# Splitting the last token tile's gate, square and transpose into two halves so the final down projection can start earlier

A Trainium2 kernel in raw Bass, reviewed for correctness before it was run.

## The reference

~~~python
import numpy as np
import jax
import jax.numpy as jnp
def _softmax(x, axis=-1):
    return jax.nn.softmax(x, axis=axis)
def _gelu(x):
    return jax.nn.gelu(x, approximate=True)
def _silu(x):
    return jax.nn.silu(x)
def _sigmoid(x):
    return jax.nn.sigmoid(x)
def _layernorm(x, axis=-1, eps=1e-05):
    m = jnp.mean(x, axis=axis, keepdims=True)
    v = jnp.var(x, axis=axis, keepdims=True)
    return (x - m) / jnp.sqrt(v + eps)
def _scatter_add(tgt, idx, src, axis=0):
    return tgt.at[idx].add(src)
def _segment_sum(src, seg, n):
    return jax.ops.segment_sum(src, seg, n)
kernel_name = 'mk_prb_d1_jaxref_r8_69f707'
def setup_inputs(seed: int=0):
    np.random.seed(seed)
    _w = jnp.asarray
    def _L0_attn_setup():
        import jax, jax.numpy as jnp
        import numpy as np
        B, S, D = (8, 256, 128)
        EPS = 1e-07
        def _loc_weights(steps):
            idx = jnp.arange(steps)
            location = jnp.abs(idx[None, :] - idx[:, None]).astype(jnp.float32)
            lw = 1.0 / (location + EPS) * (location != 0).astype(jnp.float32)
            return lw
        key = jax.random.key(seed)
        kx, kw = jax.random.split(key)
        x = jax.random.normal(kx, (B, S, D), dtype=jnp.float32)
        limit = float(np.sqrt(6.0 / (D + D)))
        W = jax.random.uniform(kw, (D, D), dtype=jnp.float32, minval=-limit, maxval=limit)
        b = jnp.zeros((D,), dtype=jnp.float32)
        return {'x': x, 'W': W, 'b': b}
    _L0_attn_in = _L0_attn_setup()
    def _L0_ffn_setup():
        import jax, jax.numpy as jnp
        import numpy as np
        BS, SLEN, DIM = (1, 256, 128)
        NUM_EXPERTS, TOP_K = (8, 2)
        HID = 176
        def _masked_grouped_mm(x, w, onehot):
            g = jnp.einsum('tk,gnk->tgn', x, w, preferred_element_type=jnp.float32)
            return jnp.einsum('tgn,tg->tn', g, onehot)
        def moe_forward(x, gate_w, expert_bias, w_up, w_down, shared_w_up, shared_w_down):
            bs, slen, dim = x.shape
            xf = x.reshape(-1, dim)
            scores = jax.nn.sigmoid((xf @ gate_w.T).astype(jnp.float32))
            biased = scores + expert_bias
            _, sel = jax.lax.top_k(biased, TOP_K)
            top_scores = jnp.take_along_axis(scores, sel, axis=-1)
            flat_sel = sel.reshape(-1)
            counts = jnp.bincount(flat_sel, length=NUM_EXPERTS)
            order = jnp.argsort(flat_sel, stable=True)
            scores_sorted = top_scores.reshape(-1)[order]
            token_ids = order // TOP_K
            routed_in = (xf[token_ids] * scores_sorted[:, None]).astype(x.dtype)
            seg = jnp.repeat(jnp.arange(NUM_EXPERTS), counts, total_repeat_length=flat_sel.shape[0])
            onehot = jax.nn.one_hot(seg, NUM_EXPERTS, dtype=jnp.float32)
            h = _masked_grouped_mm(routed_in.astype(jnp.bfloat16), w_up.astype(jnp.bfloat16), onehot)
            h = jnp.square(jax.nn.relu(h.astype(jnp.bfloat16)))
            routed_out = _masked_grouped_mm(h.astype(jnp.bfloat16), w_down.astype(jnp.bfloat16), onehot)
            routed_out = routed_out.astype(jnp.bfloat16).astype(x.dtype)
            hs = jnp.square(jax.nn.relu(xf @ shared_w_up.T))
            shared_out = hs @ shared_w_down.T
            combined = jnp.zeros((flat_sel.shape[0], dim), routed_out.dtype).at[order].set(routed_out)
            out = combined.reshape(-1, TOP_K, dim).sum(axis=1) + shared_out
            return out.reshape(bs, slen, dim)
        key = jax.random.key(seed)
        k = jax.random.split(key, 6)
        s = 0.02
        return {'x': jax.random.normal(k[0], (BS, SLEN, DIM), jnp.float32), 'gate_w': jax.random.normal(k[1], (NUM_EXPERTS, DIM), jnp.float32) * s, 'expert_bias': jnp.zeros((NUM_EXPERTS,), jnp.float32), 'w_up': jax.random.normal(k[2], (NUM_EXPERTS, HID, DIM), jnp.float32) * s, 'w_down': jax.random.normal(k[3], (NUM_EXPERTS, DIM, HID), jnp.float32) * s, 'shared_w_up': jax.random.normal(k[4], (HID, DIM), jnp.float32) * s, 'shared_w_down': jax.random.normal(k[5], (DIM, HID), jnp.float32) * s}
    _L0_ffn_in = _L0_ffn_setup()
    _d = {'L0_attn_x': _L0_attn_in['x'], 'L0_attn_W': _L0_attn_in['W'], 'L0_attn_b': _L0_attn_in['b'], 'L0_ffn_gate_w': _L0_ffn_in['gate_w'], 'L0_ffn_expert_bias': _L0_ffn_in['expert_bias'], 'L0_ffn_w_up': _L0_ffn_in['w_up'], 'L0_ffn_w_down': _L0_ffn_in['w_down'], 'L0_ffn_shared_w_up': _L0_ffn_in['shared_w_up'], 'L0_ffn_shared_w_down': _L0_ffn_in['shared_w_down']}
    _x0 = _d['L0_attn_x']
    _d['L0_attn_x'] = jax.random.normal(jax.random.fold_in(jax.random.key(seed), 1), (16, 256, 128), dtype=_x0.dtype)
    del _x0
    return _d
def reference(L0_attn_x, L0_attn_W, L0_attn_b, L0_ffn_gate_w, L0_ffn_expert_bias, L0_ffn_w_up, L0_ffn_w_down, L0_ffn_shared_w_up, L0_ffn_shared_w_down):
    def _L0_attn_ref(x, W, b):
        import jax, jax.numpy as jnp
        import numpy as np
        B, S, D = (8, 256, 128)
        EPS = 1e-07
        def _loc_weights(steps):
            idx = jnp.arange(steps)
            location = jnp.abs(idx[None, :] - idx[:, None]).astype(jnp.float32)
            lw = 1.0 / (location + EPS) * (location != 0).astype(jnp.float32)
            return lw
        steps = x.shape[1]
        x_tran = jnp.matmul(x, W) + b
        weights = jnp.einsum('bsd,btd->bst', x_tran, x)
        lw = _loc_weights(steps)
        weights = jnp.exp(jnp.tanh(weights * lw))
        off_diag = 1.0 - jnp.eye(steps, dtype=weights.dtype)
        weights = weights * off_diag
        weights = weights / (jnp.sum(weights, axis=-1, keepdims=True) + EPS)
        return jnp.matmul(weights, x)
    def _L0_ffn_ref(x, gate_w, expert_bias, w_up, w_down, shared_w_up, shared_w_down):
        import jax, jax.numpy as jnp
        import numpy as np
        BS, SLEN, DIM = (1, 256, 128)
        NUM_EXPERTS, TOP_K = (8, 2)
        HID = 176
        def _masked_grouped_mm(x, w, onehot):
            g = jnp.einsum('tk,gnk->tgn', x, w, preferred_element_type=jnp.float32)
            return jnp.einsum('tgn,tg->tn', g, onehot)
        def moe_forward(x, gate_w, expert_bias, w_up, w_down, shared_w_up, shared_w_down):
            bs, slen, dim = x.shape
            xf = x.reshape(-1, dim)
            scores = jax.nn.sigmoid((xf @ gate_w.T).astype(jnp.float32))
            biased = scores + expert_bias
            _, sel = jax.lax.top_k(biased, TOP_K)
            top_scores = jnp.take_along_axis(scores, sel, axis=-1)
            flat_sel = sel.reshape(-1)
            counts = jnp.bincount(flat_sel, length=NUM_EXPERTS)
            order = jnp.argsort(flat_sel, stable=True)
            scores_sorted = top_scores.reshape(-1)[order]
            token_ids = order // TOP_K
            routed_in = (xf[token_ids] * scores_sorted[:, None]).astype(x.dtype)
            seg = jnp.repeat(jnp.arange(NUM_EXPERTS), counts, total_repeat_length=flat_sel.shape[0])
            onehot = jax.nn.one_hot(seg, NUM_EXPERTS, dtype=jnp.float32)
            h = _masked_grouped_mm(routed_in.astype(jnp.bfloat16), w_up.astype(jnp.bfloat16), onehot)
            h = jnp.square(jax.nn.relu(h.astype(jnp.bfloat16)))
            routed_out = _masked_grouped_mm(h.astype(jnp.bfloat16), w_down.astype(jnp.bfloat16), onehot)
            routed_out = routed_out.astype(jnp.bfloat16).astype(x.dtype)
            hs = jnp.square(jax.nn.relu(xf @ shared_w_up.T))
            shared_out = hs @ shared_w_down.T
            combined = jnp.zeros((flat_sel.shape[0], dim), routed_out.dtype).at[order].set(routed_out)
            out = combined.reshape(-1, TOP_K, dim).sum(axis=1) + shared_out
            return out.reshape(bs, slen, dim)
        return moe_forward(x, gate_w, expert_bias, w_up, w_down, shared_w_up, shared_w_down)
    x = L0_attn_x
    xn = _layernorm(x, axis=-1)
    x = x + _L0_attn_ref(xn, L0_attn_W, L0_attn_b) + _L0_ffn_ref(xn, L0_ffn_gate_w, L0_ffn_expert_bias, L0_ffn_w_up, L0_ffn_w_down, L0_ffn_shared_w_up, L0_ffn_shared_w_down)
    return x
_drawn_inputs = setup_inputs
def setup_inputs(seed=0):
    import zlib
    import numpy as np
    out = dict(_drawn_inputs(seed))
    spreads = {'L0_attn_b': (0.0, 0.8), 'L0_ffn_expert_bias': (0.0, 0.8)}
    factors = {'L0_ffn_gate_w': 8.0,
     'L0_ffn_w_up': 8.0,
     'L0_ffn_w_down': 8.0,
     'L0_ffn_shared_w_up': 3.717,
     'L0_ffn_shared_w_down': 3.457}
    for name, (base, spread) in spreads.items():
        noise = np.random.default_rng([zlib.crc32(name.encode()), seed]).standard_normal(out[name].shape)
        drawn = base * np.exp(spread * noise) if base else spread * noise
        out[name] = jnp.asarray(drawn.astype(out[name].dtype))
    for name, factor in factors.items():
        out[name] = (out[name] * factor).astype(out[name].dtype)
    return out
~~~

## The kernel before

This version passed the check below.

~~~python
from contextlib import ExitStack
import concourse.bass as bass
from concourse import mybir
ALU = mybir.AluOpType
ACT = mybir.ActivationFunctionType
F32 = mybir.dt.float32
BF16 = mybir.dt.bfloat16
I32 = mybir.dt.int32
U32 = mybir.dt.uint32
P = 128
D = 128
S = 256
E = 8
HID = 176
TAIL = HID - P
NH = E * HID
KT = NH // P
Q = 2
TILES = 4
CH = TILES * P
LN_EPS = 1e-5
ATT_EPS = 1e-7
W_AT, GATE_AT, B_AT, EB_AT, EARLY = 0, D, D + 32, D + 33, D + 33 + E
SUP_AT, SDOWN_AT, STAIL_AT, LATE = 0, 192, 192 + D, 192 + D + D
def moe_attention_kernel(nc, x, early, late, up, down, out):
    NCH = x.shape[0]
    with ExitStack() as ctx:
        def sb(name, shape, dt=F32):
            return ctx.enter_context(nc.sbuf_tensor(name, shape, dt))
        def ps(name, shape, dt=F32):
            return ctx.enter_context(nc.psum_tensor(name, shape, dt))
        def sem(name):
            return ctx.enter_context(nc.semaphore(name))
        early_sb = sb("early_sb", [P, EARLY])
        late_sb = sb("late_sb", [P, LATE])
        up_raw = sb("up_raw", [P, NH])
        down_raw = sb("down_raw", [P, KT, D])
        upT = sb("upT", [P, NH], BF16)
        downT = sb("downT", [P, KT, D], BF16)
        W_sb = early_sb[:, W_AT:W_AT + D]
        gateT = early_sb[:, GATE_AT:GATE_AT + 32]
        b_sb = early_sb[:, B_AT:B_AT + 1]
        ebias = early_sb[:, EB_AT:EB_AT + E]
        supT = late_sb[:, SUP_AT:SUP_AT + 192]
        sdown_main = late_sb[:, SDOWN_AT:SDOWN_AT + D]
        sdown_tail = late_sb[:, STAIL_AT:STAIL_AT + D]
        ident = sb("ident", [P, P])
        dist_i = sb("dist_i", [P, 3 * P], I32)
        dist = sb("dist", [P, 3 * P])
        inv_dist = sb("inv_dist", [P, 3 * P])
        decay = sb("decay", [P, 4 * P])
        iota_i = sb("iota_i", [P, E], I32)
        iota_e = sb("iota_e", [P, E])
        minus_half = sb("minus_half", [P, TILES])
        x_sb = sb("x_sb", [P, NCH, TILES, D])
        stats = sb("stats", [P, TILES, 6])
        meanvar = sb("meanvar", [P, 2, TILES, 2])
        var_eps = sb("var_eps", [P, TILES])
        rstd = sb("rstd", [P, 2, TILES])
        xn = sb("xn", [P, NCH, TILES, D + 2])
        xnT = sb("xnT", [P, 4, CH])
        xnTb = sb("xnTb", [P, 4, CH], BF16)
        projT = sb("projT", [P, 2, CH])
        weighted = sb("weighted", [P, 2, Q, 2 * S])
        probs = sb("probs", [P, 2, Q, 2 * S])
        rowsum = sb("rowsum", [P, Q, 2])
        rownorm = sb("rownorm", [P, Q, 2])
        resid = sb("resid", [P, 2, TILES, D])
        final = sb("final", [P, NCH, TILES, D])
        expneg = sb("expneg", [P, P])
        onep = sb("onep", [P, TILES, E])
        scores = sb("scores", [P, TILES, E])
        biased = sb("biased", [P, TILES, E])
        top8 = sb("top8", [P, TILES, E])
        top8_at = sb("top8_at", [P, TILES, E], U32)
        match = sb("match", [P, 2, TILES, E])
        chosen = sb("chosen", [P, TILES, E])
        gates = sb("gates", [P, 2, TILES, E])
        gated = sb("gated", [P, TILES, NH], BF16)
        hidden = sb("hidden", [P, TILES, NH], BF16)
        hiddenT = sb("hiddenT", [P, 2, TILES, KT, P], BF16)
        srelu = sb("srelu", [P, 2, CH + S])
        shidden = sb("shidden", [P, 2, CH + S])
        h_ps = ps("h_ps", [P, 3 * CH])
        dots_ps = ps("dots", [P, CH])
        small = ps("small", [P, CH])
        side = ps("side", [P, CH])
        out_ps = ps("out_ps", [P, 2 * CH])
        x_loaded = [sem(f"x_loaded{c}") for c in range(NCH)]
        early_loaded, late_loaded = sem("early_loaded"), sem("late_loaded")
        up_loaded, down_loaded = sem("up_loaded"), sem("down_loaded")
        up_cast, down_cast = sem("up_cast"), sem("down_cast")
        ident_step, ident_made = sem("ident_step"), sem("ident_made")
        iotas_made, ones_set, halves_set = sem("iotas_made"), sem("ones_set"), sem("halves_set")
        iota_e_made, decay_step, inverse_made, decay_made = (
            sem("iota_e_made"), sem("decay_step"), sem("inverse_made"), sem("decay_made"))
        stats_step, stats_ready, rstd_step, rstd_ready, xn_ready = (
            sem("stats_step"), sem("stats_ready"), sem("rstd_step"), sem("rstd_ready"), sem("xn_ready"))
        first_xn_ready, match_ready, gate_step = sem("first_xn_ready"), sem("match_ready"), sem("gate_step")
        xT_made, xT_taken, xTb_ready = sem("xT_made"), sem("xT_taken"), sem("xTb_ready")
        logits_made, logits_taken = sem("logits_made"), sem("logits_taken")
        expT_made, expT_taken = sem("expT_made"), sem("expT_taken")
        proj_made, proj_taken = sem("proj_made"), sem("proj_taken")
        dots_made, dots_taken = sem("dots_made"), sem("dots_taken")
        tanh_done, exp_done, masked = sem("tanh_done"), sem("exp_done"), sem("masked")
        attn_made, attn_step, attn_taken = sem("attn_made"), sem("attn_step"), sem("attn_taken")
        topk_step, gates_ready = sem("topk_step"), sem("gates_ready")
        h_made, h_taken, squared = sem("h_made"), sem("h_taken"), sem("squared")
        hT_loaded = [[sem(f"hT_loaded{par}{t}") for t in range(TILES)] for par in range(2)]
        sup_made, sup_taken, sup_squared = sem("sup_made"), sem("sup_taken"), sem("sup_squared")
        out_made, final_ready, stored = sem("out_made"), sem("final_ready"), sem("stored")
        WARM = 12
        def wait(engine, s, value):
            if value > 0:
                engine.wait_ge(s, value)
        def proj_bank(c):
            return small if c else side
        LAST = NCH - 1
        def shared_bank(c):
            if c == 0:
                return out_ps[:, 0:CH]
            return (small if c == LAST else side)[:, :]
        def dots_bank(c, q):
            return out_ps[:, CH:2 * CH] if c == 0 and q == 1 else dots_ps[:, :]
        def out_bank(c, h):
            if c < LAST:
                return out_ps[:, h * CH:h * CH + 2 * P]
            return (dots_ps if h else small)[:, 0:2 * P]
        def out_at(c, t):
            return out_bank(c, t // 2)[:, (t % 2) * P:(t % 2 + 1) * P]
        def hT_count(c):
            return 16 * (c // 2 + 1)
        block = ctx.enter_context(nc.Block())
        @block.sync
        def _(sp):
            def load_x(c):
                sp.dma_start(x_sb[:, c, :, :].rearrange("p t d -> p (t d)"), x[c, :, :]).then_inc(x_loaded[c], 16)
            def turn(c, t):
                sp.wait_ge(squared, TILES * c + t + 1)
                wait(sp, out_made, TILES * (c - 2) + t + 1)
                sp.dma_start_transpose(hiddenT[:, c % 2, t, :, :], hidden[:, t, :]).then_inc(hT_loaded[c % 2][t], 16)
            def store_last(h):
                sp.wait_ge(final_ready, LAST + h + 1)
                sp.dma_start(out[LAST, :, 2 * h * D:(2 * h + 2) * D],
                             final[:, LAST, 2 * h:2 * h + 2, :].rearrange("p t d -> p (t d)")).then_inc(stored, 16)
            def store(c):
                sp.wait_ge(final_ready, c + 1)
                sp.dma_start(out[c, :, :], final[:, c, :, :].rearrange("p t d -> p (t d)")).then_inc(stored, 16)
            sp.dma_start(x_sb[:, 0, 0:2, :].rearrange("p t d -> p (t d)"), x[0, :, 0:2 * D]).then_inc(x_loaded[0], 16)
            load_x(1)
            sp.dma_start(late_sb[:, :], late).then_inc(late_loaded, 16)
            for c in range(2, NCH):
                load_x(c)
            for k in range(1, NCH):
                turn(k - 1, 0)
                turn(k - 1, 1)
                turn(k - 1, 2)
                if k >= 2:
                    store(k - 2)
                turn(k - 1, 3)
            for t in range(TILES):
                turn(LAST, t)
            store(LAST - 1)
            store_last(0)
            store_last(1)
            sp.wait_ge(stored, 16 * (NCH + 1))
        @block.gpsimd
        def _(pool):
            g = nc.gpsimd
            g.iota(dist_i[:, 0:2 * P], pattern=[[1, 2 * P]], base=0, channel_multiplier=-1).then_inc(iotas_made, 1)
            g.iota(dist_i[:, 2 * P:3 * P], pattern=[[1, P]], base=-P, channel_multiplier=-1).then_inc(iotas_made, 1)
            g.memset(ident[:, :], 0.0).then_inc(ident_step, 1)
            pool.wait_ge(ident_step, 1)
            g.affine_select(out=ident[:, :], in_=ident[:, :], compare_op=ALU.not_equal, fill=1.0, base=0,
                            pattern=[[-1, P]], channel_multiplier=1).then_inc(ident_made, 1)
            g.memset(minus_half[:, :], -0.5).then_inc(halves_set, 1)
            g.iota(iota_i[:, :], pattern=[[1, E]], base=0, channel_multiplier=0).then_inc(iotas_made, 1)
            def rsqrt(c):
                wait(pool, rstd_ready, c)
                pool.wait_ge(stats_ready, c + 1)
                g.tensor_scalar(var_eps[:, :], meanvar[:, c % 2, :, 1], LN_EPS, None, ALU.add).then_inc(rstd_step, 1)
                pool.wait_ge(rstd_step, c + 1)
                if c == 0:
                    pool.wait_ge(halves_set, 1)
                if c == 2:
                    pool.wait_ge(first_xn_ready, TILES)
                g.tensor_tensor(rstd[:, c % 2, :], var_eps[:, :], minus_half[:, :], ALU.pow).then_inc(rstd_ready, 1)
            def normalize(c, at=0, to=TILES):
                pool.wait_ge(rstd_ready, c + 1)
                for t in range(at, to):
                    g.tensor_scalar(xn[:, c, t, 0:D], x_sb[:, c, t, :], meanvar[:, c % 2, t, 0:1],
                                    rstd[:, c % 2, t:t + 1], ALU.subtract, ALU.mult).then_inc(xn_ready, 1)
            def make_gates(c):
                pool.wait_ge(match_ready, c + 1)
                g.tensor_tensor(chosen[:, :, :], match[:, 0, :, :], match[:, 1, :, :], ALU.add).then_inc(gate_step, 1)
                pool.wait_ge(gate_step, c + 1)
                wait(pool, h_taken, TILES * (c - 1))
                g.tensor_tensor(gates[:, c % 2, :, :], chosen[:, :, :], scores[:, :, :], ALU.mult
                                ).then_inc(gates_ready, 1)
            def finish_decay():
                pool.wait_ge(inverse_made, 3)
                for at in (3, 0):
                    g.affine_select(out=decay[:, at * P:(at + 1) * P], in_=decay[:, 0:P],
                                    compare_op=ALU.not_equal, fill=0.0, base=0, pattern=[[-1, P]],
                                    channel_multiplier=1).then_inc(decay_made, 1)
            def narrow(c):
                pool.wait_ge(xT_taken, c + 1)
                wait(pool, h_made, TILES * (c - 3))
                g.tensor_copy(xnTb[:, c % 4, :], xnT[:, c % 4, :]).then_inc(xTb_ready, 1)
            def mask(c, q):
                pool.wait_ge(exp_done, Q * c + q + 1)
                own = probs[:, c % 2, q, :].rearrange("p (n s) -> p n s", s=P)[:, 0:4:3, :]
                g.affine_select(out=own, in_=own, compare_op=ALU.not_equal, fill=0.0, base=0,
                                pattern=[[0, 2], [-1, P]], channel_multiplier=1).then_inc(masked, 1)
            def square_shared(c, part):
                pool.wait_ge(sup_taken, 2 * c + part + 1)
                wait(pool, out_made, TILES * (c - 1))
                cols = slice(0, CH) if part == 0 else slice(CH, CH + S)
                g.tensor_tensor(shidden[:, c % 2, cols], srelu[:, c % 2, cols], srelu[:, c % 2, cols], ALU.mult
                                ).then_inc(sup_squared, 1)
            def cast_down():
                pool.wait_ge(down_loaded, 16)
                g.tensor_copy(downT[:, :, :], down_raw[:, :, :]).then_inc(down_cast, 1)
            rsqrt(0)
            g.memset(xn[:, :, :, D:D + 2], 1.0).then_inc(ones_set, 1)
            narrow(0)
            rsqrt(1)
            finish_decay()
            normalize(1, 0, 2)
            make_gates(0)
            normalize(1, 2, TILES)
            for k in range(0, NCH + 1):
                f, c, n = k, k - 1, k + 2
                if c >= 0:
                    if k + 1 < NCH:
                        rsqrt(k + 1)
                        normalize(k + 1)
                    square_shared(c, 0)
                if 1 <= f < NCH:
                    make_gates(f)
                if f < NCH:
                    mask(f, 0)
                if c >= 0:
                    square_shared(c, 1)
                if f < NCH:
                    mask(f, 1)
                if k == 0:
                    cast_down()
                if k + 1 < NCH:
                    narrow(k + 1)
        @block.scalar
        def _(act):
            a = nc.scalar
            act.dma_start(x_sb[:, 0, 2:4, :].rearrange("p t d -> p (t d)"), x[0, :, 2 * D:4 * D]).then_inc(x_loaded[0], 16)
            act.dma_start(early_sb[:, :], early).then_inc(early_loaded, 16)
            act.dma_start(up_raw[:, :], up).then_inc(up_loaded, 16)
            act.dma_start(down_raw[:, :, :].rearrange("p k d -> p (k d)"), down).then_inc(down_loaded, 16)
            def cast_up():
                act.wait_ge(up_loaded, 16)
                a.activation(upT[:, :], up_raw[:, :], ACT.Copy).then_inc(up_cast, 1)
            def take_xT(c):
                act.wait_ge(xT_made, c + 1)
                wait(act, sup_made, 2 * (c - 3))
                wait(act, dots_made, Q * (c - 3))
                wait(act, xTb_ready, c - 3)
                a.activation(xnT[:, c % 4, :], small[:, :], ACT.Copy).then_inc(xT_taken, 1)
            def exp_logits(c):
                act.wait_ge(logits_made, c + 1)
                wait(act, expT_made, c)
                a.activation(expneg[:, :], small[:, 0:P], ACT.Exp, scale=-1.0).then_inc(logits_taken, 1)
            def take_proj(c):
                act.wait_ge(proj_made, c + 1)
                wait(act, dots_made, Q * (c - 1))
                a.activation(projT[:, c % 2, :], proj_bank(c)[:, :], ACT.Identity, bias=b_sb).then_inc(proj_taken, 1)
            def take_tanh(c, q):
                act.wait_ge(dots_taken, Q * c + q + 1)
                a.activation(weighted[:, c % 2, q, :], weighted[:, c % 2, q, :], ACT.Tanh).then_inc(tanh_done, 1)
            def take_exp(c, q):
                act.wait_ge(tanh_done, Q * c + q + 1)
                wait(act, attn_made, Q * (c - 2) + q + 1)
                a.activation(probs[:, c % 2, q, :], weighted[:, c % 2, q, :], ACT.Exp).then_inc(exp_done, 1)
            def relu_shared(c, part):
                act.wait_ge(sup_made, 2 * c + part + 1)
                wait(act, sup_squared, 2 * (c - 1))
                n = CH if part == 0 else S
                a.activation(srelu[:, c % 2, part * CH:part * CH + n], shared_bank(c)[:, 0:n], ACT.Relu).then_inc(sup_taken, 1)
            def square(c, t):
                act.wait_ge(h_taken, TILES * c + t + 1)
                if c >= 1:
                    act.wait_ge(hT_loaded[(c - 1) % 2][t], hT_count(c - 1))
                a.activation(hidden[:, t, :], gated[:, t, :], ACT.Square).then_inc(squared, 1)
            take_xT(0)
            exp_logits(0)
            act.wait_ge(early_loaded, 16)
            take_proj(0)
            cast_up()
            for k in range(0, NCH):
                f, c = k, k - 1
                if f >= 1:
                    exp_logits(f)
                    square(c, 0)
                    square(c, 1)
                    take_proj(f)
                if f >= 2:
                    relu_shared(c, 0)
                if f >= 1:
                    square(c, 2)
                take_tanh(f, 0)
                take_exp(f, 0)
                if f == 0:
                    relu_shared(0, 0)
                if f >= 2:
                    relu_shared(c, 1)
                if f + 1 < NCH:
                    take_xT(f + 1)
                if f >= 1:
                    square(c, 3)
                take_tanh(f, 1)
                take_exp(f, 1)
                if f == 0:
                    relu_shared(0, 1)
            relu_shared(NCH - 1, 0)
            square(NCH - 1, 0)
            square(NCH - 1, 1)
            relu_shared(NCH - 1, 1)
            square(NCH - 1, 2)
            square(NCH - 1, 3)
        @block.vector
        def _(dve):
            v = nc.vector
            def decay_distance():
                dve.wait_ge(iotas_made, 2)
                v.scalar_tensor_tensor(out=dist[:, :], in0=dist_i[:, :], scalar=-1.0, in1=dist_i[:, :],
                                       op0=ALU.mult, op1=ALU.max).then_inc(decay_step, 1)
                dve.wait_ge(decay_step, 1)
                v.tensor_scalar(inv_dist[:, :], dist[:, :], ATT_EPS, None, ALU.add).then_inc(decay_step, 1)
                dve.wait_ge(decay_step, 2)
            def decay_inverse(at, to):
                v.reciprocal(decay[:, at * P:to * P], inv_dist[:, at * P:to * P]).then_inc(inverse_made, 1)
            def expert_numbers():
                dve.wait_ge(iotas_made, 3)
                v.tensor_copy(iota_e[:, :], iota_i[:, :]).then_inc(iota_e_made, 1)
            def norm_stats(c):
                dve.wait_ge(x_loaded[c], 32 if c == 0 else 16)
                for t in range(TILES):
                    v.bn_stats(stats[:, t, :], x_sb[:, c, t, :]).then_inc(stats_step, 1)
                dve.wait_ge(stats_step, TILES * (c + 1))
                for t in range(TILES):
                    last = v.bn_aggr(meanvar[:, c % 2, t, :], stats[:, t, :])
                last.then_inc(stats_ready, 1)
            def normalize_first():
                dve.wait_ge(rstd_ready, 1)
                for t in range(TILES):
                    v.tensor_scalar(xn[:, 0, t, 0:D], x_sb[:, 0, t, :], meanvar[:, 0, t, 0:1],
                                    rstd[:, 0, t:t + 1], ALU.subtract, ALU.mult).then_inc(first_xn_ready, 1)
            K = 10
            def then(c, k):
                dve.wait_ge(topk_step, K * c + k)
            def route_scores(c):
                dve.wait_ge(expT_made, c + 1)
                v.tensor_scalar(onep[:, :, :], small[:, 0:P].rearrange("p (t e) -> p t e", t=TILES)[:, :, 0:E],
                                1.0, None, ALU.add).then_inc(expT_taken, 1)
                dve.wait_ge(expT_taken, c + 1)
                wait(dve, gates_ready, c)
                v.reciprocal(scores[:, :, :], onep[:, :, :]).then_inc(topk_step, 1)
                if c == 0:
                    dve.wait_ge(early_loaded, 16)
                then(c, 1)
                bias = ebias.rearrange("p (a e) -> p a e", a=1).to_broadcast([P, TILES, E])
                v.tensor_tensor(biased[:, :, :], scores[:, :, :], bias, ALU.add).then_inc(topk_step, 1)
            def route_top(c):
                then(c, 2)
                for t in range(TILES):
                    v.max(top8[:, t, :], biased[:, t, :]).then_inc(topk_step, 1)
            def route_index(c):
                then(c, 6)
                for t in range(TILES):
                    v.max_index(top8_at[:, t, :], top8[:, t, :], biased[:, t, :]).then_inc(topk_step, 1)
            def route_match(c):
                if c == 0:
                    dve.wait_ge(iota_e_made, 1)
                then(c, 10)
                wait(dve, gate_step, c)
                experts = iota_e[:, :].rearrange("p (t e) -> p t e", t=1).to_broadcast([P, TILES, E])
                for j in range(2):
                    last = v.tensor_tensor(match[:, j, :, :], experts,
                                           top8_at[:, :, j:j + 1].to_broadcast([P, TILES, E]), ALU.is_equal)
                last.then_inc(match_ready, 1)
            def weigh(c, q):
                if c == 0 and q == 0:
                    dve.wait_ge(decay_made, 2)
                dve.wait_ge(dots_made, Q * c + q + 1)
                wait(dve, exp_done, Q * (c - 2) + q + 1)
                v.tensor_tensor(weighted[:, c % 2, q, :], dots_bank(c, q), decay[:, :], ALU.mult
                                ).then_inc(dots_taken, 1)
            def gate(c, t):
                dve.wait_ge(h_made, TILES * c + t + 1)
                if t == 0:
                    dve.wait_ge(gates_ready, c + 1)
                wait(dve, squared, TILES * (c - 1) + t + 1)
                share = gates[:, c % 2, t, :].rearrange("p (e a) -> p e a", a=1).to_broadcast([P, E, HID])
                v.scalar_tensor_tensor(out=gated[:, t, :].rearrange("p (e h) -> p e h", e=E),
                                       in0=h_ps[:, 0:NH].rearrange("p (e h) -> p e h", e=E), scalar=0.0, in1=share,
                                       op0=ALU.max, op1=ALU.mult).then_inc(h_taken, 1)
            def attend(c, q):
                dve.wait_ge(attn_made, Q * c + q + 1)
                sums = side[:, 0:2 * (D + 1)].rearrange("p (t n) -> p t n", t=2)[:, :, D]
                v.tensor_scalar(rowsum[:, q, :], sums, ATT_EPS, None, ALU.add).then_inc(attn_step, 1)
                dve.wait_ge(attn_step, 2 * (Q * c + q) + 1)
                v.reciprocal(rownorm[:, q, :], rowsum[:, q, :]).then_inc(attn_step, 1)
                dve.wait_ge(attn_step, 2 * (Q * c + q) + 2)
                for t in range(2):
                    last = v.scalar_tensor_tensor(
                        out=resid[:, c % 2, 2 * q + t, :], in0=side[:, t * (D + 1):t * (D + 1) + D],
                        scalar=rownorm[:, q, t:t + 1], in1=x_sb[:, c, 2 * q + t, :],
                        op0=ALU.mult, op1=ALU.add)
                last.then_inc(attn_taken, 1)
            def finish_last(h):
                dve.wait_ge(out_made, TILES * LAST + 2 * h + 2)
                dve.wait_ge(attn_taken, Q * NCH)
                v.tensor_tensor(final[:, LAST, 2 * h:2 * h + 2, :],
                                out_bank(LAST, h).rearrange("p (t d) -> p t d", t=2),
                                resid[:, LAST % 2, 2 * h:2 * h + 2, :], ALU.add).then_inc(final_ready, 1)
            def finish(c):
                dve.wait_ge(out_made, TILES * (c + 1))
                dve.wait_ge(attn_taken, Q * (c + 1))
                v.tensor_tensor(final[:, c, :, :].rearrange("p (h t) d -> p h (t d)", h=2),
                                out_ps[:, :].rearrange("p (h n) -> p h n", h=2)[:, :, 0:2 * P],
                                resid[:, c % 2, :, :].rearrange("p (h t) d -> p h (t d)", h=2), ALU.add
                                ).then_inc(final_ready, 1)
            decay_distance()
            decay_inverse(0, 1)
            norm_stats(0)
            decay_inverse(1, 2)
            normalize_first()
            norm_stats(1)
            decay_inverse(2, 3)
            expert_numbers()
            for k in range(0, NCH):
                f, c, o, g = k, k - 1, k - 2, k + 1
                mid = c >= 0
                if c >= 1:
                    gate(c, 0)
                if 2 <= g < NCH:
                    norm_stats(g)
                if mid:
                    attend(c, 0)
                if c >= 1:
                    gate(c, 1)
                route_scores(f)
                if mid:
                    attend(c, 1)
                route_top(f)
                if mid:
                    gate(c, 2)
                route_index(f)
                route_match(f)
                weigh(f, 0)
                if mid:
                    gate(c, 3)
                if f == 0:
                    gate(0, 0)
                weigh(f, 1)
                if f == 0:
                    gate(0, 1)
                if o >= 0:
                    finish(o)
            gate(LAST, 0)
            attend(LAST, 0)
            gate(LAST, 1)
            gate(LAST, 2)
            attend(LAST, 1)
            gate(LAST, 3)
            finish(LAST - 1)
            finish_last(0)
            finish_last(1)
        @block.tensor
        def _(pe):
            t_ = nc.tensor
            def transpose_x(c):
                if c == 0:
                    pe.wait_ge(ident_made, 1)
                wait(pe, expT_taken if c == 1 else proj_taken, c)
                for t in range(TILES):
                    if c == 0:
                        pe.wait_ge(first_xn_ready, t + 1)
                    else:
                        pe.wait_ge(xn_ready, TILES * (c - 1) + t + 1)
                    last = t_.transpose(small[:, t * P:(t + 1) * P], xn[:, c, t, 0:D], ident[:, :])
                last.then_inc(xT_made, 1)
            def logits(c):
                if c == 0:
                    pe.wait_ge(early_loaded, 16)
                pe.wait_ge(xT_taken, c + 1)
                for t in range(TILES):
                    last = t_.matmul(small[32 * t:32 * t + 32, 0:P], gateT, xnT[:, c % 4, t * P:(t + 1) * P],
                                     start=True, stop=True)
                last.then_inc(logits_made, 1)
            def transpose_exp(c):
                pe.wait_ge(logits_taken, c + 1)
                t_.transpose(small[:, 0:P], expneg[:, :], ident[:, :]).then_inc(expT_made, 1)
            def project(c):
                if c > 0:
                    pe.wait_ge(expT_taken, c + 1)
                t_.matmul(proj_bank(c)[:, :], W_sb, xnT[:, c % 4, :], start=True, stop=True).then_inc(proj_made, 1)
            def dots(c, q):
                pe.wait_ge(proj_taken, c + 1)
                if c > 0 or q == 0:
                    wait(pe, dots_taken, Q * c + q)
                for k in range(2):
                    at = q * S + k * P
                    last = t_.matmul(dots_bank(c, q)[:, k * S:(k + 1) * S], xnT[:, c % 4, at:at + P],
                                     projT[:, c % 2, q * S:(q + 1) * S], start=True, stop=True)
                last.then_inc(dots_made, 1)
            def attend(c, q):
                pe.wait_ge(masked, Q * c + q + 1)
                if c == 0 and q == 0:
                    pe.wait_ge(ones_set, 1)
                if q == 0:
                    if c == 1:
                        pe.wait_ge(attn_taken, Q)
                    else:
                        pe.wait_ge(sup_taken if c else proj_taken, 2 * c if c else 1)
                else:
                    pe.wait_ge(attn_taken, Q * c + 1)
                for t in range(2):
                    for k in range(2):
                        last = t_.matmul(side[:, t * (D + 1):(t + 1) * (D + 1)],
                                         probs[:, c % 2, q, k * S + t * P:k * S + (t + 1) * P],
                                         xn[:, c, 2 * q + k, 0:D + 1], start=(k == 0), stop=(k == 1))
                last.then_inc(attn_made, 1)
            def shared_main(c):
                if c == 0:
                    pe.wait_ge(late_loaded, 16)
                if c == LAST:
                    pe.wait_ge(proj_taken, c + 1)
                elif c > 0:
                    pe.wait_ge(attn_taken, Q * (c + 1))
                t_.matmul(shared_bank(c), supT[:, 0:P], xnT[:, c % 4, :], start=True, stop=True).then_inc(sup_made, 1)
            def shared_tail(c):
                pe.wait_ge(sup_taken, 2 * c + 1)
                for h in range(2):
                    last = t_.matmul(shared_bank(c)[64 * h:64 * h + 64, 0:S], supT[:, P:P + 64],
                                     xnT[:, c % 4, h * S:(h + 1) * S], start=True, stop=True)
                last.then_inc(sup_made, 1)
            def up_tile(c, t):
                if c == 0 and t == 0:
                    pe.wait_ge(up_cast, 1)
                if t == 0:
                    pe.wait_ge(xTb_ready, c + 1)
                wait(pe, h_taken, TILES * c + t)
                for at in range(0, NH, CH):
                    to = min(at + CH, NH)
                    last = t_.matmul(h_ps[:, at:to], xnTb[:, c % 4, t * P:(t + 1) * P], upT[:, at:to],
                                     start=True, stop=True)
                last.then_inc(h_made, 1)
            def shared_down(c):
                pe.wait_ge(sup_squared, 2 * (c + 1))
                if c < LAST:
                    wait(pe, final_ready, c)
                    wait(pe, dots_taken, Q if c == 0 else 0)
                else:
                    pe.wait_ge(dots_taken, Q * (c + 1))
                    pe.wait_ge(proj_taken, c + 1)
                for i in range(2):
                    for h in range(2):
                        rows = slice(64 * h, 64 * h + 64)
                        t_.matmul(out_at(c, 2 * h + i), shidden[rows, c % 2, CH + i * P:CH + (i + 1) * P],
                                  sdown_tail[rows, :], start=(i == 0), stop=False, skip_group_check=True)
                for t in range(TILES):
                    t_.matmul(out_at(c, t), shidden[:, c % 2, t * P:(t + 1) * P], sdown_main,
                              start=False, stop=False, skip_group_check=True)
            def down_tile(c, t):
                if c == 0 and t == 0:
                    pe.wait_ge(down_cast, 1)
                pe.wait_ge(hT_loaded[c % 2][t], hT_count(c))
                for j in range(KT):
                    last = t_.matmul(out_at(c, t), hiddenT[:, c % 2, t, j, :], downT[:, j, :],
                                     start=False, stop=(j == KT - 1), skip_group_check=True)
                last.then_inc(out_made, 1)
            def warm_up():
                pe.wait_ge(ident_made, 1)
                for _ in range(WARM):
                    t_.matmul(out_ps[:, 0:P], ident[:, :], ident[:, :], start=True, stop=True)
            warm_up()
            transpose_x(0)
            logits(0)
            project(0)
            transpose_exp(0)
            dots(0, 0)
            dots(0, 1)
            up_tile(0, 0)
            shared_main(0)
            up_tile(0, 1)
            transpose_x(1)
            for k in range(1, NCH):
                f, c, o = k, k - 1, k - 2
                back = o >= 0
                if c >= 1:
                    up_tile(c, 0)
                attend(c, 0)
                logits(f)
                if back:
                    shared_down(o)
                if c == 0:
                    shared_tail(0)
                else:
                    up_tile(c, 1)
                if back:
                    down_tile(o, 0)
                transpose_exp(f)
                attend(c, 1)
                if back:
                    down_tile(o, 1)
                up_tile(c, 2)
                project(f)
                if c >= 1:
                    shared_main(c)
                dots(f, 0)
                up_tile(c, 3)
                if back:
                    down_tile(o, 2)
                if c >= 1:
                    shared_tail(c)
                if f + 1 < NCH:
                    transpose_x(f + 1)
                dots(f, 1)
                if back:
                    down_tile(o, 3)
            c, o = LAST, LAST - 1
            up_tile(c, 0)
            shared_main(c)
            attend(c, 0)
            up_tile(c, 1)
            shared_down(o)
            shared_tail(c)
            up_tile(c, 2)
            attend(c, 1)
            down_tile(o, 0)
            up_tile(c, 3)
            for t in range(1, TILES):
                down_tile(o, t)
            shared_down(c)
            for t in range(TILES):
                down_tile(c, t)
def kernel(**inputs):
    import numpy as _np
    import concourse.bacc as _bacc
    from concourse import mybir as _mybir
    from concourse.bass_utils import run_bass_kernel_spmd as _run
    get = {n: _np.asarray(a) for n, a in inputs.items()}
    f32 = _np.float32
    x = get["L0_attn_x"]
    NB = x.shape[0]
    NCH = NB // Q
    x_in = x.reshape(NCH, Q, 2, P, D).transpose(0, 3, 1, 2, 4).reshape(NCH, P, TILES * D)
    early = _np.zeros((P, EARLY), f32)
    early[:, W_AT:W_AT + D] = get["L0_attn_W"]
    early[:, GATE_AT:GATE_AT + E] = get["L0_ffn_gate_w"].T
    early[:, B_AT] = get["L0_attn_b"]
    early[:, EB_AT:EB_AT + E] = get["L0_ffn_expert_bias"][None, :]
    late = _np.zeros((P, LATE), f32)
    late[:, SUP_AT:SUP_AT + HID] = get["L0_ffn_shared_w_up"].T
    sdown = get["L0_ffn_shared_w_down"].T
    late[:, SDOWN_AT:SDOWN_AT + D] = sdown[0:P]
    late[0:TAIL, STAIL_AT:STAIL_AT + D] = sdown[P:HID]
    late[64:64 + TAIL, STAIL_AT:STAIL_AT + D] = sdown[P:HID]
    up = get["L0_ffn_w_up"].reshape(NH, D).T
    down = get["L0_ffn_w_down"].transpose(0, 2, 1).reshape(KT, P, D).transpose(1, 0, 2).reshape(P, KT * D)
    nc = _bacc.Bacc("TRN2", target_bir_lowering=False, num_devices=1)
    arrays, args = {}, []
    for name, a in (("x", x_in), ("early", early), ("late", late), ("up", up), ("down", down)):
        a = _np.ascontiguousarray(a)
        arrays[f"in_{name}"] = a
        args.append(nc.dram_tensor(f"in_{name}", a.shape, _mybir.dt.from_np(a.dtype), kind="ExternalInput").ap())
    args.append(nc.dram_tensor("out_y", (NCH, P, TILES * D), _mybir.dt.float32, kind="ExternalOutput").ap())
    moe_attention_kernel(nc, *args)
    r = _run(nc, [arrays], core_ids=[0])
    y = r.results[0]["out_y"].reshape(NCH, P, Q, 2, D).transpose(0, 2, 3, 1, 4)
    return _np.ascontiguousarray(y.reshape(NB, S, D))
~~~

## The change

The end of the kernel is a serial chain for the last tile: gate on VectorE, square on ScalarE, transpose DMA, then eleven down-projection matmuls. The change splits that chain for tile 3 of the last chunk. VectorE and ScalarE each handle 704 columns at a time, and SP transposes five 128-column blocks as soon as the first half is squared and the other six once the second half is. TensorE starts on the first five blocks and waits again before block five, so the second half's work overlaps the first half's transpose and matmuls.

~~~diff
--- before.py
+++ after.py
@@ -105,12 +105,15 @@
         tanh_done, exp_done, masked = sem("tanh_done"), sem("exp_done"), sem("masked")
         attn_made, attn_step, attn_taken = sem("attn_made"), sem("attn_step"), sem("attn_taken")
         topk_step, gates_ready = sem("topk_step"), sem("gates_ready")
         h_made, h_taken, squared = sem("h_made"), sem("h_taken"), sem("squared")
+        half_taken, half_squared = sem("half_taken"), sem("half_squared")
         hT_loaded = [[sem(f"hT_loaded{par}{t}") for t in range(TILES)] for par in range(2)]
         sup_made, sup_taken, sup_squared = sem("sup_made"), sem("sup_taken"), sem("sup_squared")
         out_made, final_ready, stored = sem("out_made"), sem("final_ready"), sem("stored")
         WARM = 12
+        HALF = NH // 2
+        CUT = 5
         def wait(engine, s, value):
             if value > 0:
                 engine.wait_ge(s, value)
         def proj_bank(c):
@@ -138,8 +141,16 @@
             def turn(c, t):
                 sp.wait_ge(squared, TILES * c + t + 1)
                 wait(sp, out_made, TILES * (c - 2) + t + 1)
                 sp.dma_start_transpose(hiddenT[:, c % 2, t, :, :], hidden[:, t, :]).then_inc(hT_loaded[c % 2][t], 16)
+            def turn_last():
+                par, t = LAST % 2, TILES - 1
+                sp.wait_ge(half_squared, 1)
+                sp.wait_ge(out_made, TILES * (LAST - 1))
+                sp.dma_start_transpose(hiddenT[:, par, t, 0:CUT, :], hidden[:, t, 0:CUT * P]).then_inc(hT_loaded[par][t], 16)
+                sp.wait_ge(squared, TILES * NCH)
+                sp.dma_start_transpose(hiddenT[:, par, t, CUT:KT, :], hidden[:, t, CUT * P:NH]
+                                       ).then_inc(hT_loaded[par][t], 16)
             def store_last(h):
                 sp.wait_ge(final_ready, LAST + h + 1)
                 sp.dma_start(out[LAST, :, 2 * h * D:(2 * h + 2) * D],
                              final[:, LAST, 2 * h:2 * h + 2, :].rearrange("p t d -> p (t d)")).then_inc(stored, 16)
@@ -157,10 +168,11 @@
                 turn(k - 1, 2)
                 if k >= 2:
                     store(k - 2)
                 turn(k - 1, 3)
-            for t in range(TILES):
+            for t in range(TILES - 1):
                 turn(LAST, t)
+            turn_last()
             store(LAST - 1)
             store_last(0)
             store_last(1)
             sp.wait_ge(stored, 16 * (NCH + 1))
@@ -283,8 +295,15 @@
                 act.wait_ge(sup_made, 2 * c + part + 1)
                 wait(act, sup_squared, 2 * (c - 1))
                 n = CH if part == 0 else S
                 a.activation(srelu[:, c % 2, part * CH:part * CH + n], shared_bank(c)[:, 0:n], ACT.Relu).then_inc(sup_taken, 1)
+            def square_last():
+                par, t = LAST % 2, TILES - 1
+                act.wait_ge(hT_loaded[1 - par][t], hT_count(LAST - 1))
+                act.wait_ge(half_taken, 1)
+                a.activation(hidden[:, t, 0:HALF], gated[:, t, 0:HALF], ACT.Square).then_inc(half_squared, 1)
+                act.wait_ge(h_taken, TILES * NCH)
+                a.activation(hidden[:, t, HALF:NH], gated[:, t, HALF:NH], ACT.Square).then_inc(squared, 1)
             def square(c, t):
                 act.wait_ge(h_taken, TILES * c + t + 1)
                 if c >= 1:
                     act.wait_ge(hT_loaded[(c - 1) % 2][t], hT_count(c - 1))
@@ -323,9 +342,9 @@
             square(NCH - 1, 0)
             square(NCH - 1, 1)
             relu_shared(NCH - 1, 1)
             square(NCH - 1, 2)
-            square(NCH - 1, 3)
+            square_last()
         @block.vector
         def _(dve):
             v = nc.vector
             def decay_distance():
@@ -401,8 +420,20 @@
                 share = gates[:, c % 2, t, :].rearrange("p (e a) -> p e a", a=1).to_broadcast([P, E, HID])
                 v.scalar_tensor_tensor(out=gated[:, t, :].rearrange("p (e h) -> p e h", e=E),
                                        in0=h_ps[:, 0:NH].rearrange("p (e h) -> p e h", e=E), scalar=0.0, in1=share,
                                        op0=ALU.max, op1=ALU.mult).then_inc(h_taken, 1)
+            def gate_last():
+                t = TILES - 1
+                dve.wait_ge(h_made, TILES * NCH)
+                dve.wait_ge(squared, TILES * LAST)
+                for half in range(2):
+                    cols = slice(half * HALF, (half + 1) * HALF)
+                    share = gates[:, LAST % 2, t, half * E // 2:(half + 1) * E // 2].rearrange(
+                        "p (e a) -> p e a", a=1).to_broadcast([P, E // 2, HID])
+                    v.scalar_tensor_tensor(out=gated[:, t, cols].rearrange("p (e h) -> p e h", e=E // 2),
+                                           in0=h_ps[:, cols].rearrange("p (e h) -> p e h", e=E // 2), scalar=0.0,
+                                           in1=share, op0=ALU.max, op1=ALU.mult
+                                           ).then_inc(h_taken if half else half_taken, 1)
             def attend(c, q):
                 dve.wait_ge(attn_made, Q * c + q + 1)
                 sums = side[:, 0:2 * (D + 1)].rearrange("p (t n) -> p t n", t=2)[:, :, D]
                 v.tensor_scalar(rowsum[:, q, :], sums, ATT_EPS, None, ALU.add).then_inc(attn_step, 1)
@@ -469,9 +500,9 @@
             attend(LAST, 0)
             gate(LAST, 1)
             gate(LAST, 2)
             attend(LAST, 1)
-            gate(LAST, 3)
+            gate_last()
             finish(LAST - 1)
             finish_last(0)
             finish_last(1)
         @block.tensor
@@ -574,8 +605,10 @@
                 if c == 0 and t == 0:
                     pe.wait_ge(down_cast, 1)
                 pe.wait_ge(hT_loaded[c % 2][t], hT_count(c))
                 for j in range(KT):
+                    if c == LAST and t == TILES - 1 and j == CUT:
+                        pe.wait_ge(hT_loaded[c % 2][t], hT_count(c) + 16)
                     last = t_.matmul(out_at(c, t), hiddenT[:, c % 2, t, j, :], downT[:, j, :],
                                      start=False, stop=(j == KT - 1), skip_group_check=True)
                 last.then_inc(out_made, 1)
             def warm_up():
~~~

## The check

The check is the build for the chip, then a run in the instruction-level simulator with its race detector on. The run must end, and the outputs must be finite and agree with the reference within bounds. The ways it can end:

A. it passes
B. a data race: two accesses to the same memory (SBUF, PSUM or DRAM) that nothing orders, a PSUM bank conflict among them
C. a semaphore race: a wait that different increments can meet, or an increment or clear that is not ordered with a wait and can change what the wait sees
D. deadlock or hang: instructions wait on each other for ever, whether the build finds the cycle, the simulator stops, or the run times out
E. NaN or inf turns up in an output or on the way
F. wrong values: finite, but they differ from the reference by more than the check allows
G. a read of memory that was never written or still holds another tile's data, or an access out of bounds
H. the build refuses the kernel: no space, an operand or instruction that the hardware rules do not allow, or a check of the builder such as low-precision accumulation
I. the chip stops the program with an error

## The review, before the run

Constants: `NCH` = 8, `LAST` = 7, `NH` = 1408, `KT` = 11, `HALF` = 704 and `CUT*P` = 640. The last chunk has parity 1.

**Gate halves (VectorE).** `gate_last` waits `h_made` ≥ 32 and `squared` ≥ 28, the values `gate(7, 3)` used. The gate slices are experts 0:4 and 4:8, and 4 × 176 = 704, so the shapes match. `h_ps` gets no later matmul, so there is no bank conflict. `h_taken` still ends at 32 and `half_taken` reaches 1. Safe.

**Square halves (ScalarE).** The first half waits `hT_loaded[0][3]` ≥ `hT_count(6)` = 64, so the chunk 6 transpose has finished reading `hidden[:, 3]`. It then waits `half_taken`. The second half waits `h_taken` ≥ 32. VectorE writes columns 704:1408 of `gated` while ScalarE reads 0:704, which is disjoint. Safe.

**Transpose sources and destinations.** The first DMA reads `hidden` columns 0:640, inside the first half. ScalarE meanwhile writes 704:1408, which is disjoint. The second DMA reads 640:1408 after both `half_squared` and `squared` ≥ 32. Blocks 0:5 and 5:11 are disjoint, and their offsets stay 32-byte aligned. `out_made` ≥ 24 is the old guard for reusing `hiddenT[:, 1, 3]`. Both transposes come from SP, so they form one transposing stream. Safe.

**Progress.** No new wait depends on work queued behind it. `down_tile(7, 3)` needs 64 and then 80 on `hT_loaded[1][3]`, and the increments total 16 × 5 = 80. No deadlock.

**Accumulation.** The extra TensorE wait at `j == CUT` falls inside an open group. Flags and order of the sums are unchanged, so the numbers are too.

**The transpose semaphore, which deserves the least trust.** Chunks 1, 3 and 5 bring `hT_loaded[1][3]` to 48. Both new DMAs then add 16 to it:

- `hiddenT[:, par, t, 0:CUT, :]` … `.then_inc(hT_loaded[par][t], 16)`
- `hiddenT[:, par, t, CUT:KT, :]` … `.then_inc(hT_loaded[par][t], 16)`

Between the two, SP waits only `squared` ≥ 32, which follows ScalarE's second half. Nothing waits for the first DMA to land, so both can be in flight together. The overlap is likely: about 700 elements on ScalarE take under a microsecond, while a DMA has a fixed cost near two microseconds.

TensorE waits `pe.wait_ge(hT_loaded[c % 2][t], hT_count(c))`, which is ≥ 64, and reads blocks 0 to 4. That wait should mean that the first DMA has landed. But 48 + 16 can be made of increments from both DMAs, for example 10 from the first and 6 from the second. The Trainium skill's page on DMA bandwidth and descriptors says that completion is not FIFO per issuing engine. It warns of this very case and asks for one semaphore per in-flight transfer. The second wait, for 80, needs every increment and is sound.

Before the change this could not occur. `turn(c, t)` waits `out_made` of chunk c−2, so TensorE had passed its wait before the next DMA on that semaphore was issued. The separate `x_loaded[c]` and per-parity, per-tile `hT_loaded` semaphores show the same discipline. `x_loaded[0]` and `stored` do collect several DMAs, but each is waited for only at its full total.

A detector that does not order two DMAs of one queue should report this wait. It might instead report the unordered read of `hiddenT` blocks 0:5 as a data race. If it treats the SP queue as FIFO, the kernel passes. A separate semaphore for the second transpose would cure it.

Chances: A 17%, B 7%, C 71%, D 1%, E 0.5%, F 1%, G 0.5%, H 1.5%, I 0.5%.

Forecast: C

## The result

The version failed with a semaphore race.

~~~text
SemaphoreRace: PE (I-2193) waits for semaphore $162 hT_loaded13 >= 64, which can be met by SP (I-160) (incremented it to 64) and also by SP (I-162) (incremented it to 80): on hardware the wait may pass after either.
~~~

## The repair

A later version passed the same check. Against the failing version:

~~~diff
--- before.py
+++ after.py
@@ -106,7 +106,7 @@
         attn_made, attn_step, attn_taken = sem("attn_made"), sem("attn_step"), sem("attn_taken")
         topk_step, gates_ready = sem("topk_step"), sem("gates_ready")
         h_made, h_taken, squared = sem("h_made"), sem("h_taken"), sem("squared")
-        half_taken, half_squared = sem("half_taken"), sem("half_squared")
+        half_taken, half_squared, rest_turned = sem("half_taken"), sem("half_squared"), sem("rest_turned")
         hT_loaded = [[sem(f"hT_loaded{par}{t}") for t in range(TILES)] for par in range(2)]
         sup_made, sup_taken, sup_squared = sem("sup_made"), sem("sup_taken"), sem("sup_squared")
         out_made, final_ready, stored = sem("out_made"), sem("final_ready"), sem("stored")
@@ -149,7 +149,7 @@
                 sp.dma_start_transpose(hiddenT[:, par, t, 0:CUT, :], hidden[:, t, 0:CUT * P]).then_inc(hT_loaded[par][t], 16)
                 sp.wait_ge(squared, TILES * NCH)
                 sp.dma_start_transpose(hiddenT[:, par, t, CUT:KT, :], hidden[:, t, CUT * P:NH]
-                                       ).then_inc(hT_loaded[par][t], 16)
+                                       ).then_inc(rest_turned, 16)
             def store_last(h):
                 sp.wait_ge(final_ready, LAST + h + 1)
                 sp.dma_start(out[LAST, :, 2 * h * D:(2 * h + 2) * D],
@@ -607,7 +607,7 @@
                 pe.wait_ge(hT_loaded[c % 2][t], hT_count(c))
                 for j in range(KT):
                     if c == LAST and t == TILES - 1 and j == CUT:
-                        pe.wait_ge(hT_loaded[c % 2][t], hT_count(c) + 16)
+                        pe.wait_ge(rest_turned, 16)
                     last = t_.matmul(out_at(c, t), hiddenT[:, c % 2, t, j, :], downT[:, j, :],
                                      start=False, stop=(j == KT - 1), skip_group_check=True)
                 last.then_inc(out_made, 1)
~~~

## Which parts matter

Each of these was run through the same check:

- only the part of the repair at lines 109 to 109 (from `half_taken, half_squared = sem("half_taken"), sem("half_squared")`) of the failing version: failed with a semaphore race, as before
- the repair without its part at lines 152 to 152 (from `).then_inc(hT_loaded[par][t], 16)`) of the failing version: failed with a semaphore race, as before
- the repair without its part at lines 610 to 610 (from `pe.wait_ge(hT_loaded[c % 2][t], hT_count(c) + 16)`) of the failing version: deadlocked ("DeadlockException: Deadlock detected! / simulate(): machine quiescent with 17 timeline(s) still parked — deadlock: /   core 0 I-1242: parked on SemWait { wait: SyncWait { sync_type: semaphore, id: 167, ant_name: Some("out_made"), wait_mode: sem_ge_imm, wait_value: Some(32), wait_reg: None }, receive_overhead_ns: 11 }")

## Why

**The fault.** Both transposes of `turn_last` add to one semaphore. The `0:CUT` transfer and the `CUT:KT` transfer each end in `.then_inc(hT_loaded[par][t], 16)`, with `par` = 1 and `t` = 3. The tool names this semaphore `hT_loaded13`.

The counts follow from the code:

- `turn(1, 3)`, `turn(3, 3)` and `turn(5, 3)` bring it to 16, 32 and 48.
- The first transfer of `turn_last` brings it to 64, and the second to 80.

By these values I-160 is the first transfer and I-162 the second. The wait at I-2193 is the one at the head of `down_tile(7, 3)`: `pe.wait_ge(hT_loaded[c % 2][t], hT_count(c))`, with `hT_count(7)` = 16 × 4 = 64.

That wait stands for "the first five blocks of `hiddenT` have landed". The only wait on SP between the two transfers is `sp.wait_ge(squared, TILES * NCH)`, and ScalarE meets that. It says nothing about the first transfer's completion, nor about TensorE having passed its wait. The second transfer's increments are therefore unordered with the wait for 64. The tool reports exactly that: the wait can be met by the increment to 64 and also by the one to 80.

The older uses were ordered. `turn(c, t)` waits for `out_made` of chunk c−2 at the same tile, so TensorE had consumed the previous transfer before the next was issued. `sp.wait_ge(out_made, TILES * (LAST - 1))`, which is 24, does the same for the first transfer of `turn_last`. The starting value of 48 is therefore settled, and only the second transfer is unguarded.

**The repair.** The second transfer now adds to `rest_turned`, and TensorE waits `pe.wait_ge(rest_turned, 16)` before block `CUT`. Beyond the settled 48, one transfer feeds each wait: 64 needs all of the first, and 16 needs all of the second. This is a cure, because the wait now proves what the matmuls need. The two transfers can still overlap.

The runs of parts separate the roles:

- The allocation at line 109 alone leaves the race. It only supplies the semaphore.
- Without the change at line 152 the race remains, although the wait for 80 is gone. So the wait for 80 is not what the checker objects to; the second increment of `hT_loaded13` beside the wait for 64 is.
- Without the change at line 610 no race is reported but the run deadlocks. `hT_loaded13` stops at 64, while TensorE waits for 80 at `j == CUT` in `down_tile(7, 3)`. That wait comes before the tile's `last.then_inc(out_made, 1)`, so `out_made` stops at 31. The parked wait for `out_made` ≥ 32 fits only `finish_last(1)` on VectorE, where `TILES * LAST + 2 * h + 2` is 28 + 2 + 2. VectorE thus waits for TensorE, and TensorE for an increment that no longer exists.

Line 152 removes the race, line 610 moves the matching wait, and line 109 serves both. The halves on VectorE and ScalarE, and the choice of `CUT`, are unchanged and play no part.

**Not settled.** No run shows wrong output from the failing version, or whether the two transfers overlapped in the simulator. Making SP wait for the first transfer before issuing the second would order the increments but give up the overlap. Whether the checker accepts that form is not run.

## On a chip

It could do harm: the Trainium skill's page on DMA bandwidth and descriptors says that a transfer's engines post their increments independently, and that two transfers in flight on one semaphore were observed to pass such a wait while data was still stale. Here TensorE could then read part of blocks 0 to 4 of `hiddenT[:, 1, 3]` as chunk 5 left them, giving finite wrong values in the last tile. The page's observation is not specific to transposing transfers, and this kernel was not run on a chip.

## The review in hindsight

The review was right in both letter and cause. The deciding step was asking what could make up the value 64: "48 + 16 can be made of increments from both DMAs, for example 10 from the first and 6 from the second." It also looked for what separated the two transfers, found only the wait on `squared`, and compared this with `turn(c, t)`, where the wait on `out_made` makes reuse of the semaphore safe.

It judged the second wait correctly: "The second wait, for 80, needs every increment and is sound." The tool's message names only the wait for 64, and in the run without line 152 the race stays when the wait for 80 is gone; both agree with this, though neither proves it. The cure it named, a separate semaphore for the second transpose, is the one the repair uses.

It left open whether the detector "treats the SP queue as FIFO". The tool's message answers that for this wait: queue order on SP does not order the two transfers' increments of `hT_loaded13`. The claim that the overlap is "likely" is an estimate that no run confirms, but the verdict did not need it.

## What to carry to other kernels

When one DMA is split in two so that a consumer can start early, give each part its own semaphore, or make the issuing engine wait for the first part before issuing the second, or make sure that the consumer has passed its first wait before the second part is issued. While two transfers that share a semaphore can be in flight together, a wait for a partial total does not say which of them landed; a wait for the full total needs every increment of both. When an increment moves to a new semaphore, move the waits that count on it in the same change, or an old wait may never be met, as the run without line 610 shows.
